# A change to a kernel

A Trainium2 kernel in Tile for eight cores. Each change is traced through the code before it is run; then its result is given, and at the end why.

## The inputs

From the reference program:

~~~python
kernel_name = 'mk_flamingo_gated_d1_seqx_r8_f744bf'
~~~

The reference program's inputs, by name, type and shape, before any split over the cores:

~~~text
x: bfloat16 [32, 128, 128]
ctx_1024: bfloat16 [32, 128, 128]
g_xattn: bfloat16 [1]
g_ffn: bfloat16 [1]
L0_xattn_W_q: bfloat16 [16, 128, 8]
L0_xattn_W_k: bfloat16 [16, 128, 8]
L0_xattn_W_v: bfloat16 [16, 128, 8]
L0_xattn_W_o: bfloat16 [128, 128]
L0_xattn_b_o: bfloat16 [128]
L0_ffn_W1: bfloat16 [512, 128]
L0_ffn_b1: bfloat16 [512]
L0_ffn_W2: bfloat16 [128, 512]
L0_ffn_b2: bfloat16 [128]
~~~

## The kernel

This version passes the check below.

~~~python
import concourse.bass as bass
import concourse.tile as tile
from concourse import mybir
from concourse.libnrt import get_dma_mask_from_physical, logical_to_physical_core_id
BF16 = mybir.dt.bfloat16
F32 = mybir.dt.float32
ACT = mybir.ActivationFunctionType
ALU = mybir.AluOpType
AX = mybir.AxisListType
NB = 4
S = 128
D = 128
H = 16
DK = 8
EPS = 1e-5
SCALE = 1.0 / 8.0**0.5
def input_shard_spec():
    eight = ("core_a", "core_b", "hbm")
    return {"x": (eight, None, None), "ctx_1024": (eight, None, None)}
def kernel(tc: tile.TileContext, ins: dict, outs: list) -> None:
    nc = tc.nc
    x, ctx = ins["x"], ins["ctx_1024"]
    out = outs[0]
    Pool = mybir.EngineType.Pool
    SP = mybir.EngineType.SP
    PE, DVE, ACTE = mybir.EngineType.PE, mybir.EngineType.DVE, mybir.EngineType.Activation
    with (
        tc.sbuf_pool(name="const", bufs=1) as const,
        tc.sbuf_pool(name="work", bufs=2) as work,
        tc.psum_pool(name="ps_s", bufs=2) as ps_s,
        tc.psum_pool(name="ps_m", bufs=2) as ps_m,
        tc.psum_pool(name="ps_1", bufs=1) as ps_1,
        tc.manual_schedule(engines={PE, DVE, ACTE, Pool}),
    ):
        def bank(shape, dt, name):
            return ps_m.tile(shape, dt, name=name, tag="m")
        xr = const.tile([S, NB, D], BF16, name="xr")
        cr = const.tile([128, 4, D], BF16, name="cr")
        wn3 = [const.tile([16, D * DK], BF16, name=f"w{n}") for n in "qkv"]
        w3 = [ins[f"L0_xattn_W_{n}"].rearrange("h d k -> h (d k)") for n in "qkv"]
        gt = const.tile([128, 2], BF16, name="gt")
        w1n = const.tile([128, 4, D], BF16, name="w1n")
        w2n = const.tile([128, 512], BF16, name="w2n")
        won = const.tile([128, 128], BF16, name="won")
        bo = const.tile([1, 128], BF16, name="bo")
        b1 = const.tile([4, 128], BF16, name="b1")
        b2 = const.tile([1, 128], BF16, name="b2")
        nc.gpsimd.dma_start(out=cr[:], in_=ctx.rearrange("b (q i) d -> (b q) i d", i=4))
        nc.sync.dma_start(out=xr[:, 0, :], in_=x[0])
        nc.sync.dma_start(out=wn3[0][:], in_=w3[0])
        nc.sync.dma_start(out=wn3[1][:], in_=w3[1])
        nc.sync.dma_start(out=xr[:, 1:NB, :], in_=x[1:NB].rearrange("b s d -> s b d"))
        nc.sync.dma_start(out=wn3[2][:], in_=w3[2])
        nc.sync.dma_start(out=w1n[:], in_=ins["L0_ffn_W1"].rearrange("(c p) d -> p c d", p=128))
        nc.sync.dma_start(out=w2n[:], in_=ins["L0_ffn_W2"][:, :])
        nc.sync.dma_start(out=won[:], in_=ins["L0_xattn_W_o"][:, :])
        nc.sync.dma_start(out=gt[:, 0:1], in_=ins["g_xattn"][:].partition_broadcast(128))
        nc.sync.dma_start(out=gt[:, 1:2], in_=ins["g_ffn"][:].partition_broadcast(128))
        nc.sync.dma_start(out=bo[:], in_=ins["L0_xattn_b_o"][:].unsqueeze(0))
        nc.sync.dma_start(out=b1[:], in_=ins["L0_ffn_b1"][:].rearrange("(c p) -> c p", c=4))
        nc.sync.dma_start(out=b2[:], in_=ins["L0_ffn_b2"][:].unsqueeze(0))
        ones = const.tile([128, 128], BF16, name="ones")
        nc.vector.memset(ones[:], 1.0)
        warm = const.tile([128, 1], F32, name="warm")
        nc.vector.memset(warm[:], 0.0)
        nc.scalar.activation(warm[:], warm[:], ACT.Exp)
        nhalf = const.tile([128, NB], F32, name="nhalf")
        nc.vector.memset(nhalf[:], -0.5)
        onesf = const.tile([128, 128], F32, name="onesf")
        nc.vector.memset(onesf[:], 1.0)
        ident = const.tile([128, 128], BF16, name="ident")
        nc.gpsimd.affine_select(
            out=ident[:], in_=ones[:], compare_op=ALU.is_equal, fill=0.0,
            base=0, pattern=[[-1, 128]], channel_multiplier=1,
        )
        mk = const.tile([128, 4, 4], BF16, name="mk")
        nc.gpsimd.affine_select(
            out=mk[:], in_=ones[:, 0:16].rearrange("p (j g) -> p j g", j=4), compare_op=ALU.is_ge, fill=0.0,
            base=0, pattern=[[-8, 4], [-32, 4]], channel_multiplier=1,
        )
        nc.gpsimd.affine_select(
            out=mk[:], in_=mk[:], compare_op=ALU.is_ge, fill=0.0,
            base=7, pattern=[[8, 4], [32, 4]], channel_multiplier=-1,
        )
        mf = const.tile([128, 4], F32, name="mf")
        m4 = const.tile([128, 4, S], BF16, name="m4")
        sel4 = const.tile([4, 4, 128], BF16, name="sel4")
        vau = const.tile([128, NB, H, DK + 1], BF16, name="vau")
        spare = ps_s.tile([128, 2, 512], F32, name="spare", tag="s")
        def spin(n):
            for _ in range(n):
                nc.tensor.matmul(spare[:, 0, 0:128], ones[:], ones[:], start=True, stop=True)
        st1 = const.tile([128, NB, 6], F32, name="st1")
        mv1 = const.tile([128, NB, 2], F32, name="mv1")
        rs1 = const.tile([128, NB], F32, name="rs1")
        xn = const.tile([128, NB, D], BF16, name="xn")
        qbd = [const.tile([128, 4, S], BF16, name=f"qbd{b}") for b in range(NB)]
        def bn(st, src, b):
            nc.vector.bn_stats(st[:, b, :], src[:, b, :])
        def aggr(st, mv, b):
            nc.vector.bn_aggr(mv[:, b, :], st[:, b, :])
        def eps(mv, lo, hi):
            nc.vector.tensor_scalar(out=mv[:, lo:hi, 1], in0=mv[:, lo:hi, 1], scalar1=EPS, scalar2=None, op0=ALU.add)
        def rstd(rs, mv, lo, hi):
            nc.gpsimd.tensor_tensor(out=rs[:, lo:hi], in0=mv[:, lo:hi, 1], in1=nhalf[:, lo:hi], op=ALU.pow)
        def ln_apply(dst, src, b, mv, rs, eng=None):
            (eng or nc.vector).tensor_scalar(
                out=dst, in0=src, scalar1=mv[:, b, 0:1], scalar2=rs[:, b : b + 1],
                op0=ALU.subtract, op1=ALU.mult,
            )
        def tr(src, name):
            p = bank([128, 128], BF16, name)
            nc.tensor.transpose(p[:], src, ident[:])
            return p
        xnT = [const.tile([128, S], BF16, name=f"xnT{b}") for b in range(NB)]
        qs = {}
        def q_apply(b, eng=None):
            ln_apply(xn[:, b, :], xr[:, b, :], b, mv1, rs1, eng)
        def q_tr(b):
            qs[b] = tr(xn[:, b, :], "pxt")
        def q_copy(b):
            nc.vector.tensor_copy(xnT[b][:], qs[b][:])
        def q_mm(b):
            qs[b] = bank([128, S], F32, "pq")
            nc.tensor.matmul(qs[b][:], wt[0], xnT[b][:], start=True, stop=True)
        def q_mask(b, lo=0, hi=4):
            nc.vector.tensor_tensor(
                out=qbd[b][:, lo:hi], in0=qs[b][:].unsqueeze(1).to_broadcast([128, hi - lo, S]), in1=m4[:, lo:hi],
                op=ALU.mult,
            )
        wt3 = const.tile([128, 3, H, DK], BF16, name="wt3")
        wt = [wt3[:, i].rearrange("d h k -> d (h k)") for i in range(3)]
        def w_t(i, p):
            v = wn3[i][:].rearrange("w (d k) -> w k d", k=DK)
            for k in range(DK):
                nc.tensor.transpose(p[:, k, :], v[:, k, :], ident[0:16, 0:16])
        def w_copy(i, p):
            nc.scalar.copy(wt3[:, i], p[:].rearrange("d k h -> d h k"))
        def chunk_mask():
            nc.vector.tensor_copy(m4[:], mf[:].unsqueeze(2).to_broadcast([128, 4, S]))
        pT = const.tile([128, NB, H, S], BF16, name="pT")
        x1 = const.tile([128, NB, D], F32, name="x1")
        rec = const.tile([128, NB, H], F32, name="rec")
        units = {}
        def scores(u, cuts=1):
            b, gg = divmod(u, 2)
            ps = ps_s.tile([128, 2, 4, S], F32, name="ps", tag="s")
            units[u] = ps
            step = 4 // cuts
            for c in range(cuts):
                for i in range(2):
                    g = 2 * gg + i
                    js = slice(c * step, c * step + step)
                    nc.tensor.matmul(
                        ps[:, i, js], kT[32 * g : 32 * g + 32, b, :], qbd[b][32 * g : 32 * g + 32, js, :],
                        start=True, stop=True,
                    )
        def expu(u):
            b, gg = divmod(u, 2)
            nc.scalar.activation(
                pT[:, b, 8 * gg : 8 * gg + 8, :], units.pop(u)[:].rearrange("t i j s -> t (i j) s"), ACT.Exp, scale=SCALE
            )
        def pv_unit(u):
            b, gg = divmod(u, 2)
            for h in range(8 * gg, 8 * gg + 8):
                nc.tensor.matmul(po[:, b % 2, h, :], pT[:, b, h, :], vau[:, b, h, :], start=True, stop=True)
        os_ = [const.tile([128, H, DK], BF16, name=f"o{b}") for b in range(NB)]
        def norm(b, lo=0, hi=H):
            hs = slice(lo, hi)
            nc.vector.reciprocal(rec[:, b, hs], po[:, b % 2, hs, DK])
            nc.vector.tensor_tensor(
                out=os_[b][:, hs], in0=po[:, b % 2, hs, 0:DK],
                in1=rec[:, b, hs].unsqueeze(2).to_broadcast([128, hi - lo, DK]), op=ALU.mult,
            )
        oT = [const.tile([128, 128], BF16, name=f"oT{b}") for b in range(NB)]
        ot = {}
        def o_base(b):
            nc.tensor.matmul(x1p[:, b, :], ident[:], xr[:, b, :], start=True, stop=False)
            nc.tensor.matmul(x1p[:, b, :], ones[0:1, :], bog[:], start=False, stop=False)
        def o_tr(b):
            ot[b] = tr(os_[b][:].rearrange("s h k -> s (h k)"), "pot")
        def o_copy(b):
            nc.vector.tensor_copy(oT[b][:], ot[b][:])
        def o_mm(b):
            nc.tensor.matmul(x1p[:, b, :], oT[b][:], woT[:], start=False, stop=True)
        st2 = const.tile([128, NB, 6], F32, name="st2")
        mv2 = const.tile([128, NB, 2], F32, name="mv2")
        rs2 = const.tile([128, NB], F32, name="rs2")
        mine = [const.tile([128, D], BF16, name=f"mine{b}") for b in range(NB)]
        xT2 = [const.tile([128, S], BF16, name=f"xT2{b}") for b in range(NB)]
        hid = {}
        xn2 = [const.tile([128, D], BF16, name=f"xn2{b}") for b in range(NB)]
        f1t = {}
        def l_apply(b):
            ln_apply(xn2[b][:], x1p[:, b, :], b, mv2, rs2)
        def l_tr(b):
            f1t[b] = tr(xn2[b][:], "pxt2")
        def l_copy(b):
            nc.vector.tensor_copy(xT2[b][:], f1t[b][:])
        def keep(b):
            nc.scalar.copy(x1[:, b, :], x1p[:, b, :])
        def f1(b):
            ph = ps_s.tile([128, 4, S], F32, name="ph", tag="s")
            nc.tensor.matmul(ph[:], b1[:], sel4[:], start=True, stop=False)
            for c in range(4):
                nc.tensor.matmul(ph[:, c, :], w1T[:, c, :], xT2[b][:], start=False, stop=c == 3)
            hid[b] = ph
        def gelu(b):
            hT = work.tile([128, 4, S], BF16, name="hT")
            nc.scalar.activation(hT[:], hid[b][:], ACT.Gelu)
            hid[b] = hT
        def f2(b):
            pf = bank([128, D], F32, "pf")
            nc.tensor.matmul(pf[:], ones[0:1, :], b2[:], start=True, stop=False)
            for c in range(4):
                nc.tensor.matmul(pf[:], hid[b][:, c, :], w2T[:, c, :], start=False, stop=c == 3)
            hid[b] = pf
        def fin(b):
            nc.vector.scalar_tensor_tensor(
                out=mine[b][:], in0=hid[b][:], scalar=tg[:, 1:2], in1=x1[:, b, :], op0=ALU.mult, op1=ALU.add
            )
        wn = [w1n[:].rearrange("p c d -> p (c d)"), w2n[:]]
        rsum = const.tile([128, 2], F32, name="rsum")
        th = const.tile([128, 2], F32, name="th")
        nth = const.tile([128, 2], F32, name="nth")
        wT = [const.tile([128, 4, 128], BF16, name=f"wT{i}") for i in range(2)]
        w1T, w2T = wT
        pos = [const.tile([128, 512], BF16, name=f"pos{i}") for i in range(2)]
        neg = [const.tile([128, 512], BF16, name=f"neg{i}") for i in range(2)]
        nident = const.tile([128, 128], BF16, name="nident")
        def w_sum(i):
            nc.vector.tensor_reduce(rsum[:, i : i + 1], wn[i], AX.X, ALU.add, apply_absolute_value=True)
        def w_thr_mm(i):
            qs["t"] = bank([128, 1], F32, "pth")
            nc.tensor.matmul(qs["t"][:], onesf[:], rsum[:, i : i + 1], start=True, stop=True)
        def w_thr(i):
            c = slice(i, i + 1)
            nc.vector.tensor_scalar(
                out=th[:, c], in0=qs["t"][:], scalar1=0.5 / 65536.0, scalar2=0.5e-8, op0=ALU.mult, op1=ALU.max
            )
            nc.vector.tensor_scalar(out=nth[:, c], in0=th[:, c], scalar1=-1.0, scalar2=None, op0=ALU.mult)
        def w_pos(i, eng, lo=0, hi=512):
            eng.tensor_scalar(out=pos[i][:, lo:hi], in0=wn[i][:, lo:hi], scalar1=th[:, i : i + 1], scalar2=None, op0=ALU.is_gt)
        def w_neg(i, eng, lo=0, hi=512):
            eng.tensor_scalar(out=neg[i][:, lo:hi], in0=wn[i][:, lo:hi], scalar1=nth[:, i : i + 1], scalar2=None, op0=ALU.is_lt)
        def w_tr(i):
            for c in range(4):
                cs = slice(c * 128, c * 128 + 128)
                nc.tensor.matmul(pwt[:, i, c, :], pos[i][:, cs], ident[:], start=True, stop=False)
                nc.tensor.matmul(pwt[:, i, c, :], neg[i][:, cs], nident[:], start=False, stop=True)
        def w_out(i):
            nc.scalar.copy(wT[i][:], pwt[:, i])
        tg = const.tile([128, 2], F32, name="tg")
        woT = const.tile([128, 128], BF16, name="woT")
        bog = const.tile([1, 128], BF16, name="bog")
        def wo_tr():
            qs["o"] = tr(won[:], "pwo")
        def wo_prep():
            nc.vector.tensor_scalar(out=woT[:], in0=qs["o"][:], scalar1=tg[:, 0:1], scalar2=None, op0=ALU.mult)
            nc.vector.tensor_scalar(out=bog[:], in0=bo[:], scalar1=tg[0:1, 0:1], scalar2=None, op0=ALU.mult)
        V, G = nc.vector, nc.gpsimd
        nc.gpsimd.memset(vau[:, :, :, DK : DK + 1], 1.0)
        spin(15)
        bn(st1, xr, 0)
        aggr(st1, mv1, 0)
        eps(mv1, 0, 1)
        rstd(rs1, mv1, 0, 1)
        nc.vector.tensor_reduce(mf[:], mk[:], AX.X, ALU.add)
        chunk_mask()
        pwq = ps_1.tile([128, DK, 16], BF16, name="pwq", tag="po")
        w_t(0, pwq)
        w_copy(0, pwq)
        pc = ps_1.tile([128, 4, 128], BF16, name="pct", tag="x1")
        for i in range(4):
            nc.tensor.transpose(pc[:, i, :], cr[:, i, :], ident[:])
        cxT = const.tile([128, NB, 4, 32], BF16, name="cxT")
        nc.scalar.copy(cxT[:], pc[:].rearrange("d i (b q) -> d b i q", q=32))
        cxf = cxT[:].rearrange("d b i q -> d (b i q)")
        pwk = bank([128, DK, 16], BF16, "pwk")
        w_t(1, pwk)
        w_copy(1, pwk)
        q_apply(0)
        bn(st1, xr, 1)
        q_tr(0)
        aggr(st1, mv1, 1)
        q_copy(0)
        eps(mv1, 1, 2)
        rstd(rs1, mv1, 1, 2)
        bn(st1, xr, 2)
        q_mm(0)
        kT = const.tile([128, NB, S], BF16, name="kT")
        pk = ps_s.tile([128, NB, S], F32, name="pk", tag="s")
        nc.tensor.matmul(pk[:, 0], wt[1], cxf[:, 0:S], start=True, stop=True)
        nc.scalar.copy(kT[:, 0], pk[:, 0])
        q_mask(0, 0, 2)
        for j in (2, 3):
            nc.scalar.mul(qbd[0][:, j, :], qs[0][:], mf[:, j : j + 1])
        nc.tensor.matmul(pk[:, 1:NB], wt[1], cxf[:, S:], start=True, stop=True)
        pwv = bank([128, DK, 16], BF16, "pwv")
        w_t(2, pwv)
        scores(0, 2)
        w_copy(2, pwv)
        bn(st1, xr, 3)
        q_apply(1)
        q_tr(1)
        aggr(st1, mv1, 2)
        aggr(st1, mv1, 3)
        eps(mv1, 2, 4)
        rstd(rs1, mv1, 2, 4)
        q_apply(2, G)
        q_apply(3, G)
        nc.gpsimd.tensor_scalar(out=nident[:], in0=ident[:], scalar1=-1.0, scalar2=None, op0=ALU.mult)
        nc.gpsimd.affine_select(
            out=sel4[:], in_=ones[0:4, :].unsqueeze(1).to_broadcast([4, 4, 128]), compare_op=ALU.is_equal, fill=0.0,
            base=0, pattern=[[-1, 4], [0, 128]], channel_multiplier=1,
        )
        expu(0)
        nc.vector.tensor_copy(kT[:, 1:NB], pk[:, 1:NB])
        q_copy(1)
        pv = bank([128, NB, H, DK], F32, "pv")
        for b in range(NB):
            nc.tensor.matmul(pv[:, b].rearrange("t h k -> t (h k)"), cxf[:, S * b : S * b + S], wt[2], start=True, stop=True)
        q_mm(1)
        scores(1)
        nc.scalar.activation(tg[:], gt[:], ACT.Tanh)
        expu(1)
        q_mask(1)
        q_tr(2)
        q_copy(2)
        nc.vector.tensor_copy(vau[:, :, :, 0:DK], pv[:])
        po = ps_1.tile([128, 2, H, DK + 1], F32, name="po", tag="po")
        x1p = ps_1.tile([128, NB, D], F32, name="x1p", tag="x1")
        scores(2)
        expu(2)
        q_mm(2)
        pv_unit(0)
        q_mask(2)
        q_tr(3)
        q_copy(3)
        q_mm(3)
        scores(3)
        expu(3)
        pv_unit(1)
        w_sum(1)
        norm(0)
        o_tr(0)
        w_thr_mm(1)
        q_mask(3)
        o_copy(0)
        w_thr(1)
        w_pos(1, G, 0, 256)
        w_pos(1, G, 256, 512)
        wo_tr()
        wo_prep()
        scores(4)
        expu(4)
        pv_unit(2)
        o_base(0)
        o_mm(0)
        bn(st2, x1p, 0)
        aggr(st2, mv2, 0)
        eps(mv2, 0, 1)
        rstd(rs2, mv2, 0, 1)
        w_neg(1, G, 0, 256)
        scores(5)
        expu(5)
        pv_unit(3)
        w_sum(0)
        norm(1)
        o_tr(1)
        o_base(1)
        w_thr_mm(0)
        l_apply(0)
        o_copy(1)
        w_thr(0)
        o_mm(1)
        l_tr(0)
        w_neg(1, G, 256, 512)
        scores(6)
        expu(6)
        pv_unit(4)
        w_pos(0, V)
        w_neg(0, V)
        l_copy(0)
        bn(st2, x1p, 1)
        aggr(st2, mv2, 1)
        eps(mv2, 1, 2)
        rstd(rs2, mv2, 1, 2)
        scores(7)
        expu(7)
        pv_unit(5)
        norm(2)
        o_tr(2)
        o_base(2)
        l_apply(1)
        o_copy(2)
        o_mm(2)
        l_tr(1)
        l_copy(1)
        bn(st2, x1p, 2)
        aggr(st2, mv2, 2)
        eps(mv2, 2, 3)
        rstd(rs2, mv2, 2, 3)
        pwt = ps_s.tile([128, 2, 4, 128], F32, name="pwt", tag="s")
        w_tr(0)
        w_tr(1)
        pv_unit(6)
        norm(3, 0, 8)
        w_out(0)
        pv_unit(7)
        w_out(1)
        norm(3, 8, 16)
        o_tr(3)
        f1(0)
        o_base(3)
        o_copy(3)
        o_mm(3)
        l_apply(2)
        l_tr(2)
        bn(st2, x1p, 3)
        aggr(st2, mv2, 3)
        eps(mv2, 3, 4)
        rstd(rs2, mv2, 3, 4)
        l_copy(2)
        f1(1)
        gelu(0)
        keep(0)
        gelu(1)
        f2(0)
        keep(1)
        keep(2)
        fin(0)
        l_apply(3)
        l_tr(3)
        l_copy(3)
        f1(2)
        gelu(2)
        keep(3)
        f1(3)
        gelu(3)
        f2(1)
        fin(1)
        f2(2)
        fin(2)
        f2(3)
        fin(3)
        gat = [nc.dram_tensor(f"gat{b}", [8, S, D], BF16) for b in range(NB)]
        ov = out.rearrange("(r b) s d -> b r (s d)", b=NB)
        with tc.collective(
            replica_groups=[list(range(8))], shared_outs=[e[:] for e in gat], sems=NB
        ) as cc:
            for arm in tc.SwitchCoreId([Pool, SP], n=128):
                phys = int(arm) % 128
                rank = arm.logical % 8
                base = arm.logical - rank
                p_of = [logical_to_physical_core_id(base + r, arm.node_id_4) for r in range(8)]
                if rank == 0:
                    cc.wait_entry_barrier(synchronizes=[gat[NB - 1][:]])
                    for b in range(NB):
                        nc.sync.dma_start(out=out[b], in_=mine[b][:])
                        cc.wait_inc(
                            cc.sems[b],
                            sum(get_dma_mask_from_physical(p_of[r], phys).bit_count() for r in range(1, 8)),
                            acquire=[gat[b][:]],
                        )
                        nc.sync.dma_start(out=ov[b, 1:8], in_=gat[b][1:8].rearrange("r s d -> r (s d)"))
                else:
                    for b in range(NB):
                        cc.remote_dma(
                            gat[b][rank], mine[b][:], remote_sem=cc.sems[b],
                            pid=p_of[0] % 8, routing_id=arm.pa.rid,
                            dma_engine_mask=get_dma_mask_from_physical(phys, p_of[0]),
                        )
~~~

## The check

Each version is built for the chip and then run in the instruction-level simulator with its race detector on. The run must end, and the outputs must be finite and agree with the reference within bounds. A version can fail by a data race, a semaphore race, a deadlock, NaN or inf, wrong values, a read of memory that it has not written, or a refusal by the build. The simulator fills memory that was never written with NaN and refuses most reads of bytes that still belong to an earlier tile. Tile gives a tile its slot at its first write; tiles of one tag take their slots in the order in which the code first writes them, while other ready work may be reordered; a deadlock over slots is found when the kernel is built.

## Change 1, to the kernel above

~~~diff
--- before.py
+++ after.py
@@ -14,6 +14,19 @@
 DK = 8
 EPS = 1e-5
 SCALE = 1.0 / 8.0**0.5
+ORDER = """
+    mf m4 sel4 bn0 wqtr aggr0 eps0 wktr rstd0 wqcopy ctr nident qapply0 wkcopy bn1 qtr0 bn3 ccopy
+    wvtr aggr1 qcopy0 eps1 bn2 qmm0 rstd1 aggr3 kmm0 wvcopy kmm1 aggr2 qmask0 kcopy0 qapply1 tanh
+    scores0 kcopy1 eps2 wsum0 qtr1 rstd2 scores1 exp0 qcopy1 wsum1 qmm1 qapply2 vmm exp1 qmask1
+    qapply3 vcopy scores2 qtr2 scores3 exp2 qcopy2 qmm2 qtr3 pv0 qmask2 pv1 exp3 qcopy3 scores4
+    recip0 qmm3 pv2 norm0 qmask3 wthrmm1 exp4 scores5 wthr1 pv3 bog w2posa wthrmm0 exp5 pv4 wthr0
+    scores6 recip1 w2posb otr0 norm1 obase0 wotr exp6 w1neg scores7 woprep pv5 ocopy0 w2nega w1pos
+    omm0 obase1 recip2 exp7 otr1 pv6 lbn0 norm2 wtr0 ocopy1 w2negb recip3a laggr0 otr2 norm3a omm1
+    pv7 leps0 wout0 ocopy2 lbn1 fb0 lrstd0 keep0 wtr1 laggr1 recip3b keep1 leps1 norm3 obase2 lrstd1
+    lapply0 omm2 otr3 wout1 obase3 lbn2 ltr0 ocopy3 table laggr2 lapply1 omm3 fb1 leps2 lbn3 ltr1
+    lrstd2 lcopy0 laggr3 f10 leps3 lcopy1 lapply2 lrstd3 keep3 f11 gelu0 ltr2 lapply3 gelu1 fb2
+    lcopy2 ltr3 f12 lcopy3 fb3 gelu2 f13 f20 gelu3 f22 fin0 keep2 f23 fin2 fin3 f21 fin1
+"""
 def input_shard_spec():
     eight = ("core_a", "core_b", "hbm")
     return {"x": (eight, None, None), "ctx_1024": (eight, None, None)}
@@ -43,8 +56,8 @@
         w2n = const.tile([128, 512], BF16, name="w2n")
         won = const.tile([128, 128], BF16, name="won")
         bo = const.tile([1, 128], BF16, name="bo")
-        b1 = const.tile([4, 128], BF16, name="b1")
-        b2 = const.tile([1, 128], BF16, name="b2")
+        bias = const.tile([128, 3, 128], BF16, name="bias")
+        nc.vector.memset(bias[:], 0.0)
         nc.gpsimd.dma_start(out=cr[:], in_=ctx.rearrange("b (q i) d -> (b q) i d", i=4))
         nc.sync.dma_start(out=xr[:, 0, :], in_=x[0])
         nc.sync.dma_start(out=wn3[0][:], in_=w3[0])
@@ -57,8 +70,8 @@
         nc.sync.dma_start(out=gt[:, 0:1], in_=ins["g_xattn"][:].partition_broadcast(128))
         nc.sync.dma_start(out=gt[:, 1:2], in_=ins["g_ffn"][:].partition_broadcast(128))
         nc.sync.dma_start(out=bo[:], in_=ins["L0_xattn_b_o"][:].unsqueeze(0))
-        nc.sync.dma_start(out=b1[:], in_=ins["L0_ffn_b1"][:].rearrange("(c p) -> c p", c=4))
-        nc.sync.dma_start(out=b2[:], in_=ins["L0_ffn_b2"][:].unsqueeze(0))
+        nc.sync.dma_start(out=bias[0:4, 0, :], in_=ins["L0_ffn_b1"][:].rearrange("(c p) -> c p", c=4))
+        nc.sync.dma_start(out=bias[0:1, 1, :], in_=ins["L0_ffn_b2"][:].unsqueeze(0))
         ones = const.tile([128, 128], BF16, name="ones")
         nc.vector.memset(ones[:], 1.0)
         warm = const.tile([128, 1], F32, name="warm")
@@ -84,7 +97,7 @@
         )
         mf = const.tile([128, 4], F32, name="mf")
         m4 = const.tile([128, 4, S], BF16, name="m4")
-        sel4 = const.tile([4, 4, 128], BF16, name="sel4")
+        sel4 = const.tile([128, 4, 128], BF16, name="sel4")
         vau = const.tile([128, NB, H, DK + 1], BF16, name="vau")
         spare = ps_s.tile([128, 2, 512], F32, name="spare", tag="s")
         def spin(n):
@@ -121,7 +134,7 @@
         def q_copy(b):
             nc.vector.tensor_copy(xnT[b][:], qs[b][:])
         def q_mm(b):
-            qs[b] = bank([128, S], F32, "pq")
+            qs[b] = bank([128, S], BF16, "pq")
             nc.tensor.matmul(qs[b][:], wt[0], xnT[b][:], start=True, stop=True)
         def q_mask(b, lo=0, hi=4):
             nc.vector.tensor_tensor(
@@ -130,31 +143,21 @@
             )
         wt3 = const.tile([128, 3, H, DK], BF16, name="wt3")
         wt = [wt3[:, i].rearrange("d h k -> d (h k)") for i in range(3)]
-        def w_t(i, p):
-            v = wn3[i][:].rearrange("w (d k) -> w k d", k=DK)
-            for k in range(DK):
-                nc.tensor.transpose(p[:, k, :], v[:, k, :], ident[0:16, 0:16])
-        def w_copy(i, p):
-            nc.scalar.copy(wt3[:, i], p[:].rearrange("d k h -> d h k"))
         def chunk_mask():
             nc.vector.tensor_copy(m4[:], mf[:].unsqueeze(2).to_broadcast([128, 4, S]))
         pT = const.tile([128, NB, H, S], BF16, name="pT")
         x1 = const.tile([128, NB, D], F32, name="x1")
         rec = const.tile([128, NB, H], F32, name="rec")
         units = {}
-        def scores(u, cuts=1):
+        def scores(u):
             b, gg = divmod(u, 2)
             ps = ps_s.tile([128, 2, 4, S], F32, name="ps", tag="s")
             units[u] = ps
-            step = 4 // cuts
-            for c in range(cuts):
-                for i in range(2):
-                    g = 2 * gg + i
-                    js = slice(c * step, c * step + step)
-                    nc.tensor.matmul(
-                        ps[:, i, js], kT[32 * g : 32 * g + 32, b, :], qbd[b][32 * g : 32 * g + 32, js, :],
-                        start=True, stop=True,
-                    )
+            for i in range(2):
+                g = 2 * gg + i
+                nc.tensor.matmul(
+                    ps[:, i], kT[32 * g : 32 * g + 32, b, :], qbd[b][32 * g : 32 * g + 32, :, :], start=True, stop=True
+                )
         def expu(u):
             b, gg = divmod(u, 2)
             nc.scalar.activation(
@@ -165,18 +168,18 @@
             for h in range(8 * gg, 8 * gg + 8):
                 nc.tensor.matmul(po[:, b % 2, h, :], pT[:, b, h, :], vau[:, b, h, :], start=True, stop=True)
         os_ = [const.tile([128, H, DK], BF16, name=f"o{b}") for b in range(NB)]
+        def recip(b, lo=0, hi=H):
+            nc.vector.reciprocal(rec[:, b, lo:hi], po[:, b % 2, lo:hi, DK])
         def norm(b, lo=0, hi=H):
-            hs = slice(lo, hi)
-            nc.vector.reciprocal(rec[:, b, hs], po[:, b % 2, hs, DK])
             nc.vector.tensor_tensor(
-                out=os_[b][:, hs], in0=po[:, b % 2, hs, 0:DK],
-                in1=rec[:, b, hs].unsqueeze(2).to_broadcast([128, hi - lo, DK]), op=ALU.mult,
+                out=os_[b][:, lo:hi, :], in0=po[:, b % 2, lo:hi, 0:DK],
+                in1=rec[:, b, lo:hi].unsqueeze(2).to_broadcast([128, hi - lo, DK]), op=ALU.mult,
             )
         oT = [const.tile([128, 128], BF16, name=f"oT{b}") for b in range(NB)]
         ot = {}
         def o_base(b):
             nc.tensor.matmul(x1p[:, b, :], ident[:], xr[:, b, :], start=True, stop=False)
-            nc.tensor.matmul(x1p[:, b, :], ones[0:1, :], bog[:], start=False, stop=False)
+            nc.tensor.matmul(x1p[:, b, :], ones[:], bias[:, 2, :], start=False, stop=False)
         def o_tr(b):
             ot[b] = tr(os_[b][:].rearrange("s h k -> s (h k)"), "pot")
         def o_copy(b):
@@ -199,19 +202,19 @@
             nc.vector.tensor_copy(xT2[b][:], f1t[b][:])
         def keep(b):
             nc.scalar.copy(x1[:, b, :], x1p[:, b, :])
+        def fb(b):
+            hid[b] = ps_s.tile([128, 4, S], F32, name="ph", tag="s")
+            nc.tensor.matmul(hid[b][:], bias[:, 0, :], sel4[:], start=True, stop=False)
         def f1(b):
-            ph = ps_s.tile([128, 4, S], F32, name="ph", tag="s")
-            nc.tensor.matmul(ph[:], b1[:], sel4[:], start=True, stop=False)
             for c in range(4):
-                nc.tensor.matmul(ph[:, c, :], w1T[:, c, :], xT2[b][:], start=False, stop=c == 3)
-            hid[b] = ph
+                nc.tensor.matmul(hid[b][:, c, :], w1T[:, c, :], xT2[b][:], start=False, stop=c == 3)
         def gelu(b):
-            hT = work.tile([128, 4, S], BF16, name="hT")
+            hT = const.tile([128, 4, S], BF16, name=f"hT{b}")
             nc.scalar.activation(hT[:], hid[b][:], ACT.Gelu)
             hid[b] = hT
         def f2(b):
             pf = bank([128, D], F32, "pf")
-            nc.tensor.matmul(pf[:], ones[0:1, :], b2[:], start=True, stop=False)
+            nc.tensor.matmul(pf[:], ones[:], bias[:, 1, :], start=True, stop=False)
             for c in range(4):
                 nc.tensor.matmul(pf[:], hid[b][:, c, :], w2T[:, c, :], start=False, stop=c == 3)
             hid[b] = pf
@@ -243,207 +246,120 @@
             eng.tensor_scalar(out=pos[i][:, lo:hi], in0=wn[i][:, lo:hi], scalar1=th[:, i : i + 1], scalar2=None, op0=ALU.is_gt)
         def w_neg(i, eng, lo=0, hi=512):
             eng.tensor_scalar(out=neg[i][:, lo:hi], in0=wn[i][:, lo:hi], scalar1=nth[:, i : i + 1], scalar2=None, op0=ALU.is_lt)
-        def w_tr(i):
-            for c in range(4):
-                cs = slice(c * 128, c * 128 + 128)
-                nc.tensor.matmul(pwt[:, i, c, :], pos[i][:, cs], ident[:], start=True, stop=False)
-                nc.tensor.matmul(pwt[:, i, c, :], neg[i][:, cs], nident[:], start=False, stop=True)
-        def w_out(i):
-            nc.scalar.copy(wT[i][:], pwt[:, i])
         tg = const.tile([128, 2], F32, name="tg")
         woT = const.tile([128, 128], BF16, name="woT")
-        bog = const.tile([1, 128], BF16, name="bog")
         def wo_tr():
             qs["o"] = tr(won[:], "pwo")
         def wo_prep():
             nc.vector.tensor_scalar(out=woT[:], in0=qs["o"][:], scalar1=tg[:, 0:1], scalar2=None, op0=ALU.mult)
-            nc.vector.tensor_scalar(out=bog[:], in0=bo[:], scalar1=tg[0:1, 0:1], scalar2=None, op0=ALU.mult)
+        def bog():
+            nc.vector.tensor_scalar(out=bias[0:1, 2, :], in0=bo[:], scalar1=tg[0:1, 0:1], scalar2=None, op0=ALU.mult)
         V, G = nc.vector, nc.gpsimd
+        cxT = const.tile([128, NB, 4, 32], BF16, name="cxT")
+        cxf = cxT[:].rearrange("d b i q -> d (b i q)")
+        kT = const.tile([128, NB, S], BF16, name="kT")
+        po = ps_1.tile([128, 2, H, DK + 1], F32, name="po", tag="po")
+        x1p = ps_1.tile([128, NB, D], F32, name="x1p", tag="x1")
+        hold = {}
+        def wtr(i):
+            if i == 0:
+                hold[i] = po[:].rearrange("p a h k -> p (a h k)")[:, 0:64].bitcast(BF16).rearrange("p (k h) -> p k h", h=16)
+            elif i == 1:
+                hold[i] = po[:].rearrange("p a h k -> p (a h k)")[:, 64:128].bitcast(BF16).rearrange("p (k h) -> p k h", h=16)
+            else:
+                hold[i] = bank([128, DK, 16], BF16, "pwv")[:]
+            v = wn3[i][:].rearrange("w (d k) -> w k d", k=DK)
+            for k in range(DK):
+                nc.tensor.transpose(hold[i][:, k, :], v[:, k, :], ident[0:16, 0:16])
+        def wcopy(i):
+            nc.scalar.copy(wt3[:, i], hold.pop(i).rearrange("d k h -> d h k"))
+        def ctr():
+            hold["c"] = x1p[:].rearrange("p b d -> p (b d)")[:, 0:256].bitcast(BF16).rearrange("p (i c) -> p i c", i=4)
+            for i in range(4):
+                nc.tensor.transpose(hold["c"][:, i, :], cr[:, i, :], ident[:])
+        def ccopy():
+            nc.scalar.copy(cxT[:], hold.pop("c").rearrange("d i (b q) -> d b i q", q=32))
+        def kmm(part):
+            if part == 0:
+                hold["k"] = ps_s.tile([128, NB, S], BF16, name="pk", tag="s")
+                nc.tensor.matmul(hold["k"][:, 0], wt[1], cxf[:, 0:S], start=True, stop=True)
+            else:
+                nc.tensor.matmul(hold["k"][:, 1:NB], wt[1], cxf[:, S:], start=True, stop=True)
+        def kcopy(part):
+            if part == 0:
+                nc.scalar.copy(kT[:, 0], hold["k"][:, 0])
+            else:
+                nc.vector.tensor_copy(kT[:, 1:NB], hold["k"][:, 1:NB])
+        def vmm():
+            hold["v"] = bank([128, NB, H, DK], BF16, "pv")
+            for b in range(NB):
+                nc.tensor.matmul(
+                    hold["v"][:, b].rearrange("t h k -> t (h k)"), cxf[:, S * b : S * b + S], wt[2], start=True, stop=True
+                )
+        def vcopy():
+            nc.vector.tensor_copy(vau[:, :, :, 0:DK], hold["v"][:])
+        def do_sel4():
+            nc.gpsimd.affine_select(
+                out=sel4[:], in_=ones[:].unsqueeze(1).to_broadcast([128, 4, 128]), compare_op=ALU.is_equal, fill=0.0,
+                base=0, pattern=[[-1, 4], [0, 128]], channel_multiplier=1,
+            )
+        def w_back(i):
+            if "w" not in hold:
+                hold["w"] = ps_s.tile([128, 2, 4, 128], F32, name="pwt", tag="s")
+            for c in range(4):
+                cs = slice(c * 128, c * 128 + 128)
+                nc.tensor.matmul(hold["w"][:, i, c, :], pos[i][:, cs], ident[:], start=True, stop=False)
+                nc.tensor.matmul(hold["w"][:, i, c, :], neg[i][:, cs], nident[:], start=False, stop=True)
+        steps = {
+            "mf": lambda: nc.vector.tensor_reduce(mf[:], mk[:], AX.X, ALU.add),
+            "m4": chunk_mask,
+            "ctr": ctr, "ccopy": ccopy, "vmm": vmm, "vcopy": vcopy, "sel4": do_sel4, "bog": bog,
+            "nident": lambda: nc.gpsimd.tensor_scalar(out=nident[:], in0=ident[:], scalar1=-1.0, scalar2=None, op0=ALU.mult),
+            "tanh": lambda: nc.scalar.activation(tg[:], gt[:], ACT.Tanh),
+            "wotr": wo_tr, "woprep": wo_prep,
+            "w1pos": lambda: w_pos(0, V), "w1neg": lambda: w_neg(0, V),
+            "w2posa": lambda: w_pos(1, G, 0, 256), "w2posb": lambda: w_pos(1, G, 256, 512),
+            "w2nega": lambda: w_neg(1, G, 0, 256), "w2negb": lambda: w_neg(1, G, 256, 512),
+            "recip3a": lambda: recip(3, 0, 8), "norm3a": lambda: norm(3, 0, 8),
+            "recip3b": lambda: recip(3, 8, H),
+            "table": lambda: None,
+        }
+        for i, n in enumerate("qkv"):
+            steps[f"w{n}tr"] = lambda i=i: wtr(i)
+            steps[f"w{n}copy"] = lambda i=i: wcopy(i)
+        for i in range(2):
+            steps |= {
+                f"kmm{i}": lambda i=i: kmm(i), f"kcopy{i}": lambda i=i: kcopy(i),
+                f"wsum{i}": lambda i=i: w_sum(i), f"wthrmm{i}": lambda i=i: w_thr_mm(i), f"wthr{i}": lambda i=i: w_thr(i),
+                f"wtr{i}": lambda i=i: w_back(i),
+                f"wout{i}": lambda i=i: nc.scalar.copy(wT[i][:], hold["w"][:, i]),
+            }
+        for lo, hi in ((0, 1), (1, 2), (2, 4)):
+            steps[f"eps{lo}"] = lambda lo=lo, hi=hi: eps(mv1, lo, hi)
+            steps[f"rstd{lo}"] = lambda lo=lo, hi=hi: rstd(rs1, mv1, lo, hi)
+        for b in range(NB):
+            steps |= {
+                f"bn{b}": lambda b=b: bn(st1, xr, b), f"aggr{b}": lambda b=b: aggr(st1, mv1, b),
+                f"qapply{b}": lambda b=b: q_apply(b, V if b < 2 else G),
+                f"qtr{b}": lambda b=b: q_tr(b), f"qcopy{b}": lambda b=b: q_copy(b), f"qmm{b}": lambda b=b: q_mm(b),
+                f"qmask{b}": lambda b=b: q_mask(b),
+                f"recip{b}": lambda b=b: recip(b), f"norm{b}": lambda b=b: norm(b, 8 if b == 3 else 0, H),
+                f"otr{b}": lambda b=b: o_tr(b), f"ocopy{b}": lambda b=b: o_copy(b),
+                f"obase{b}": lambda b=b: o_base(b), f"omm{b}": lambda b=b: o_mm(b),
+                f"lbn{b}": lambda b=b: bn(st2, x1p, b), f"laggr{b}": lambda b=b: aggr(st2, mv2, b),
+                f"leps{b}": lambda b=b: eps(mv2, b, b + 1), f"lrstd{b}": lambda b=b: rstd(rs2, mv2, b, b + 1),
+                f"lapply{b}": lambda b=b: l_apply(b), f"ltr{b}": lambda b=b: l_tr(b), f"lcopy{b}": lambda b=b: l_copy(b),
+                f"keep{b}": lambda b=b: keep(b), f"fb{b}": lambda b=b: fb(b), f"f1{b}": lambda b=b: f1(b),
+                f"gelu{b}": lambda b=b: gelu(b), f"f2{b}": lambda b=b: f2(b), f"fin{b}": lambda b=b: fin(b),
+            }
+        for u in range(2 * NB):
+            steps |= {
+                f"scores{u}": lambda u=u: scores(u), f"exp{u}": lambda u=u: expu(u), f"pv{u}": lambda u=u: pv_unit(u),
+            }
         nc.gpsimd.memset(vau[:, :, :, DK : DK + 1], 1.0)
         spin(15)
-        bn(st1, xr, 0)
-        aggr(st1, mv1, 0)
-        eps(mv1, 0, 1)
-        rstd(rs1, mv1, 0, 1)
-        nc.vector.tensor_reduce(mf[:], mk[:], AX.X, ALU.add)
-        chunk_mask()
-        pwq = ps_1.tile([128, DK, 16], BF16, name="pwq", tag="po")
-        w_t(0, pwq)
-        w_copy(0, pwq)
-        pc = ps_1.tile([128, 4, 128], BF16, name="pct", tag="x1")
-        for i in range(4):
-            nc.tensor.transpose(pc[:, i, :], cr[:, i, :], ident[:])
-        cxT = const.tile([128, NB, 4, 32], BF16, name="cxT")
-        nc.scalar.copy(cxT[:], pc[:].rearrange("d i (b q) -> d b i q", q=32))
-        cxf = cxT[:].rearrange("d b i q -> d (b i q)")
-        pwk = bank([128, DK, 16], BF16, "pwk")
-        w_t(1, pwk)
-        w_copy(1, pwk)
-        q_apply(0)
-        bn(st1, xr, 1)
-        q_tr(0)
-        aggr(st1, mv1, 1)
-        q_copy(0)
-        eps(mv1, 1, 2)
-        rstd(rs1, mv1, 1, 2)
-        bn(st1, xr, 2)
-        q_mm(0)
-        kT = const.tile([128, NB, S], BF16, name="kT")
-        pk = ps_s.tile([128, NB, S], F32, name="pk", tag="s")
-        nc.tensor.matmul(pk[:, 0], wt[1], cxf[:, 0:S], start=True, stop=True)
-        nc.scalar.copy(kT[:, 0], pk[:, 0])
-        q_mask(0, 0, 2)
-        for j in (2, 3):
-            nc.scalar.mul(qbd[0][:, j, :], qs[0][:], mf[:, j : j + 1])
-        nc.tensor.matmul(pk[:, 1:NB], wt[1], cxf[:, S:], start=True, stop=True)
-        pwv = bank([128, DK, 16], BF16, "pwv")
-        w_t(2, pwv)
-        scores(0, 2)
-        w_copy(2, pwv)
-        bn(st1, xr, 3)
-        q_apply(1)
-        q_tr(1)
-        aggr(st1, mv1, 2)
-        aggr(st1, mv1, 3)
-        eps(mv1, 2, 4)
-        rstd(rs1, mv1, 2, 4)
-        q_apply(2, G)
-        q_apply(3, G)
-        nc.gpsimd.tensor_scalar(out=nident[:], in0=ident[:], scalar1=-1.0, scalar2=None, op0=ALU.mult)
-        nc.gpsimd.affine_select(
-            out=sel4[:], in_=ones[0:4, :].unsqueeze(1).to_broadcast([4, 4, 128]), compare_op=ALU.is_equal, fill=0.0,
-            base=0, pattern=[[-1, 4], [0, 128]], channel_multiplier=1,
-        )
-        expu(0)
-        nc.vector.tensor_copy(kT[:, 1:NB], pk[:, 1:NB])
-        q_copy(1)
-        pv = bank([128, NB, H, DK], F32, "pv")
-        for b in range(NB):
-            nc.tensor.matmul(pv[:, b].rearrange("t h k -> t (h k)"), cxf[:, S * b : S * b + S], wt[2], start=True, stop=True)
-        q_mm(1)
-        scores(1)
-        nc.scalar.activation(tg[:], gt[:], ACT.Tanh)
-        expu(1)
-        q_mask(1)
-        q_tr(2)
-        q_copy(2)
-        nc.vector.tensor_copy(vau[:, :, :, 0:DK], pv[:])
-        po = ps_1.tile([128, 2, H, DK + 1], F32, name="po", tag="po")
-        x1p = ps_1.tile([128, NB, D], F32, name="x1p", tag="x1")
-        scores(2)
-        expu(2)
-        q_mm(2)
-        pv_unit(0)
-        q_mask(2)
-        q_tr(3)
-        q_copy(3)
-        q_mm(3)
-        scores(3)
-        expu(3)
-        pv_unit(1)
-        w_sum(1)
-        norm(0)
-        o_tr(0)
-        w_thr_mm(1)
-        q_mask(3)
-        o_copy(0)
-        w_thr(1)
-        w_pos(1, G, 0, 256)
-        w_pos(1, G, 256, 512)
-        wo_tr()
-        wo_prep()
-        scores(4)
-        expu(4)
-        pv_unit(2)
-        o_base(0)
-        o_mm(0)
-        bn(st2, x1p, 0)
-        aggr(st2, mv2, 0)
-        eps(mv2, 0, 1)
-        rstd(rs2, mv2, 0, 1)
-        w_neg(1, G, 0, 256)
-        scores(5)
-        expu(5)
-        pv_unit(3)
-        w_sum(0)
-        norm(1)
-        o_tr(1)
-        o_base(1)
-        w_thr_mm(0)
-        l_apply(0)
-        o_copy(1)
-        w_thr(0)
-        o_mm(1)
-        l_tr(0)
-        w_neg(1, G, 256, 512)
-        scores(6)
-        expu(6)
-        pv_unit(4)
-        w_pos(0, V)
-        w_neg(0, V)
-        l_copy(0)
-        bn(st2, x1p, 1)
-        aggr(st2, mv2, 1)
-        eps(mv2, 1, 2)
-        rstd(rs2, mv2, 1, 2)
-        scores(7)
-        expu(7)
-        pv_unit(5)
-        norm(2)
-        o_tr(2)
-        o_base(2)
-        l_apply(1)
-        o_copy(2)
-        o_mm(2)
-        l_tr(1)
-        l_copy(1)
-        bn(st2, x1p, 2)
-        aggr(st2, mv2, 2)
-        eps(mv2, 2, 3)
-        rstd(rs2, mv2, 2, 3)
-        pwt = ps_s.tile([128, 2, 4, 128], F32, name="pwt", tag="s")
-        w_tr(0)
-        w_tr(1)
-        pv_unit(6)
-        norm(3, 0, 8)
-        w_out(0)
-        pv_unit(7)
-        w_out(1)
-        norm(3, 8, 16)
-        o_tr(3)
-        f1(0)
-        o_base(3)
-        o_copy(3)
-        o_mm(3)
-        l_apply(2)
-        l_tr(2)
-        bn(st2, x1p, 3)
-        aggr(st2, mv2, 3)
-        eps(mv2, 3, 4)
-        rstd(rs2, mv2, 3, 4)
-        l_copy(2)
-        f1(1)
-        gelu(0)
-        keep(0)
-        gelu(1)
-        f2(0)
-        keep(1)
-        keep(2)
-        fin(0)
-        l_apply(3)
-        l_tr(3)
-        l_copy(3)
-        f1(2)
-        gelu(2)
-        keep(3)
-        f1(3)
-        gelu(3)
-        f2(1)
-        fin(1)
-        f2(2)
-        fin(2)
-        f2(3)
-        fin(3)
+        for name in ORDER.split():
+            steps[name]()
         gat = [nc.dram_tensor(f"gat{b}", [8, S, D], BF16) for b in range(NB)]
         ov = out.rearrange("(r b) s d -> b r (s d)", b=NB)
         with tc.collective(
~~~

### Trace

1. The diff in order.
 - `ORDER` is a string of step names that replaces the straight-line schedule.
 - `b1`, `b2` and `bog` become rows of `bias` [128,3,128] BF16, zeroed first on VectorE.
 - `sel4` grows to 128 partitions.
 - `q_mm` allocates its `m` bank as BF16.
 - `scores` loses its cuts.
 - `norm` is split into `recip` and `norm`.
 - `o_base` and `f2` contract over 128 rows. `f1` is split into `fb` and `f1`. `hT` becomes four const tiles.
 - `wtr(0)` and `wtr(1)` write bitcast pieces of `po`; `ctr` writes a bitcast piece of `x1p`.
 - `pk` (tag `s`) and `pv` (tag `m`) become BF16.
 - A dictionary of lambdas runs `ORDER`. The collective is untouched.

2. Bias rows: who writes them before they are read? `nc.vector.memset(bias[:], 0.0)` precedes the DMAs into `bias[0:4, 0, :]` and `bias[0:1, 1, :]` in program order, and `bog` writes `bias[0:1, 2, :]`. In `ORDER`, `tanh` precedes `bog`, and `bog` precedes `obase0`. The other rows are zero, so `ones[:]` as stationary over 128 rows adds row 0 only. For `fb`, `sel4` row p equals 1 where p equals the group index, so rows 4 to 127 are zero on both sides. The values stay the same.

3. Tag `s`, two slots of 4 KiB. First writes: spare A, `kmm0` B, scores0 A, scores1 B, scores2 A and so on to scores7 B, `wtr0` A, `fb0` B, `fb1` A, `fb2` B, `fb3` A. Does each release come earlier? scores0 follows the spins; scores1 follows `kcopy1`; scores2 follows exp0; scores7 follows exp5; `wtr0` follows exp6; `fb0` follows exp7; `fb1` follows `wout1`; `fb2` follows `gelu0`; `fb3` follows `gelu1`. All are listed in that order, so no cycle appears here.

4. Tag `m`, two slots. The writers are qtr0, wvtr, qmm0, qtr1, qmm1, vmm, qtr2, qmm2, qtr3, qmm3, wthrmm1, wthrmm0, otr0, wotr, otr1, otr2, otr3, ltr0 to ltr3, f20, f22, f23, f21. Each is sure of a free slot if it follows the readers of the tile two places earlier.
 - First: qmm0 after qcopy0; qtr1 after wvcopy; qmm1 after qmask0; vmm after qcopy1; qtr2 after qmask1; qmm2 after vcopy.
 - Middle: qmm3 after qmask2; wthrmm1 after qcopy3; wthrmm0 after qmask3; otr0 after wthr1; wotr after wthr0; otr1 after ocopy0; otr2 after woprep.
 - Last: otr3 after ocopy1; ltr0 after ocopy2; ltr2 after lcopy0; f20 after lcopy2; f22 after lcopy3; f23 after fin0; f21 after fin2.

 `qs["t"]` is overwritten by wthrmm0 only after `wthr1` has been traced. The tag closes without a stall.

5. `po` reuse. The tile is 2·16·9·4 = 1152 bytes, within one bank. `wtr(0)` covers fp32 columns 0 to 63, that is 128 BF16, and `wtr(1)` covers 64 to 127. Could `wktr` on TensorE meet `wqcopy` on ScalarE in that bank? Both touch one tile, and Tile serializes same-bank pairs of two engines within a tensor. pv0 comes after both copies. pv4 overwrites half 0 after `recip0 norm0`; pv6 overwrites half 1 after `recip1 norm1`; `recip3a norm3a` follow pv6, and `recip3b norm3` follow pv7. `x1p` likewise: `ccopy` empties it long before `obase0`.

6. Accumulation in the `x1p` bank. A start clears the bits of the whole bank by the Trainium skill's "PSUM — Partial Sum Buffer". Does another start fall between a base and its closing matmul? The sequence is obase0, omm0, obase1, omm1, obase2, omm2, obase3, omm3. No second start intervenes, and earlier data stay because only bits are cleared. For `fb` and `f1`, one start covers 512 columns of its own bank, and the four later matmuls add.

7. Remaining order. eps2 follows aggr2 and aggr3; qapply2 and qapply3 follow rstd2; kmm0 follows wkcopy and ccopy; scores0 follows qmask0 and kcopy0; scores2 follows kcopy1. keep0, keep1, keep3 and keep2 each precede their `fin`. w1pos and w1neg follow wthr0; wtr1 follows w2negb. The name `norm3` maps to columns 8 to 16, after `norm3a`. Every listed name has a step. The four `mine` tiles are written before the collective.

8. The dtype of the new PSUM outputs. The changed line is `qs[b] = bank([128, S], BF16, "pq")`, followed by `nc.tensor.matmul(qs[b][:], wt[0], xnT[b][:], start=True, stop=True)`. That is a plain matmul, not `nc.tensor.transpose`. The same holds for `hold["k"] = ps_s.tile([128, NB, S], BF16, ...)` and `hold["v"] = bank([128, NB, H, DK], BF16, "pv")`. Is a BF16 matmul output legal on this chip? The PSUM page's engine-access table gives TensorE writes as fp32 out on TRN2, except transposes, which write the input dtype uncast. All three are matmuls with a weight operand, so the exception does not cover them. Before the change they were F32, and only transposes had BF16 banks (`pxt`, `pwq`, `pct`).

9. Could those outputs be harmless if accepted? Each group is one matmul with start and stop, its values are cast to BF16 by the next copy or mask in any case, and VectorE and ScalarE may read any dtype from PSUM. Nothing numeric would break, so the matter rests on operand legality. The line that would enforce it is inside the builder and not printed.

10. Weighing. Slots, order, accumulation bits and initialisation close. The one access outside the stated hardware rule is the BF16 output of the plain matmuls in `q_mm`, `kmm` and `vmm`, met on every schedule while the kernel is built. The forecast is a refusal by the build; what remains open is whether the builder tests this dtype.

Verdict before the run: the build refuses it (chance of passing: 27 in 100).

### Result

The version was refused by the build.

~~~text
AssertionError: matmul output must be fp32 out.dtype=bfloat16
~~~

## Trying a fix

Step 8 found this fault. "matmul output must be fp32 out.dtype=bfloat16" is the builder's form of its rule: `qmm0` is the first step in `ORDER` to hand a plain matmul a BF16 output, the tile `pq`. The tiles `pk` and `pv` would be refused next, so all three need F32.

~~~diff
--- before.py
+++ after.py
@@ -135,5 +135,5 @@
             nc.vector.tensor_copy(xnT[b][:], qs[b][:])
         def q_mm(b):
-            qs[b] = bank([128, S], BF16, "pq")
+            qs[b] = bank([128, S], F32, "pq")
             nc.tensor.matmul(qs[b][:], wt[0], xnT[b][:], start=True, stop=True)
         def q_mask(b, lo=0, hi=4):
@@ -282,5 +282,5 @@
         def kmm(part):
             if part == 0:
-                hold["k"] = ps_s.tile([128, NB, S], BF16, name="pk", tag="s")
+                hold["k"] = ps_s.tile([128, NB, S], F32, name="pk", tag="s")
                 nc.tensor.matmul(hold["k"][:, 0], wt[1], cxf[:, 0:S], start=True, stop=True)
             else:
@@ -292,5 +292,5 @@
                 nc.vector.tensor_copy(kT[:, 1:NB], hold["k"][:, 1:NB])
         def vmm():
-            hold["v"] = bank([128, NB, H, DK], BF16, "pv")
+            hold["v"] = bank([128, NB, H, DK], F32, "pv")
             for b in range(NB):
                 nc.tensor.matmul(
~~~

Every plain matmul then writes F32. `pk` and `pv` take 2048 bytes per partition, one bank each, and `pq` takes 512, so the slot sizes of tags `s` and `m` do not grow and PSUM stays at 16 KiB. Copies and masks still cast to BF16. The remaining risk is a fault hidden behind the refusal, in the steps after `qmm0`; the listed order shows each reader after its writer and each slot released in time. Chance of passing: 87 in 100.

The patched version passed the check.

The patched version passed, so with F32 in `pq`, `pk` and `pv` the build accepts the version and nothing behind the refusal failed the check; it was not run on a chip. The patch cures the fault and adds no order. It gives up only the BF16 form of those three tiles. The `pk` and `pv` hunks were not tested alone, and no other printed plain matmul writes BF16.

## Why change 1 failed

The deciding rule is the one that the build enforces, and the Trainium skill's page "PSUM — Partial Sum Buffer" agrees: on TRN2 TensorE writes fp32 to PSUM, except for transposes, which write the input dtype. Before the change, `pq`, `pk` and `pv` were declared F32. The BF16 tiles from `tr` and the BF16 views in `wtr` and `ctr` fall under the exception.

On a chip. The build refuses this version, so no program exists and nothing reaches a chip.

The trace in hindsight. The forecast was right, and step 8 decided it: it set the three declarations against the rule and its exception for transposes.

Steps 3 to 6, on the slots of tags `s` and `m`, the 1152 bytes of `po` and the `x1p` accumulation, hold against the code, and the passing run agrees with them.

Step 9 left the enforcement to unprinted builder lines, and step 10 kept that doubt open. The message settles it: the builder does test the output dtype. Step 9's "Nothing numeric would break" stays untested, because no version with those BF16 outputs was ever run.

The trace named no second fault, and none showed. The patched version keeps the bitcast transposes into `po` and `x1p`, so the passing run shows them accepted.

To carry over. When a change alters the dtype of a PSUM tile, list each instruction that writes it: on trn2 a plain matmul output must stay fp32, and of TensorE's writes only a transpose may write the narrower input dtype.
